# A change to a kernel

A Trainium2 kernel in raw Bass. Each change is traced through the code before it is run; then its result is given, and at the end why.

## The inputs

From the reference program:

~~~python
kernel_name = 'mk_adaln_d1_jaxref_r8_1d7159'
~~~

The reference program's inputs, by name, type and shape:

~~~text
L0_attn_x: float32 [16, 256, 128]
L0_attn_Wq: float32 [128, 128]
L0_attn_Wk: float32 [128, 128]
L0_attn_Wv: float32 [128, 128]
L0_attn_Wo: float32 [128, 128]
L0_ffn_Wqkv: float32 [6, 128, 3072]
L0_ffn_q_scale: float32 [6, 64]
L0_ffn_k_scale: float32 [6, 64]
L0_ffn_Wo: float32 [6, 1024, 128]
L0_ffn_ln_g: float32 [6, 128]
L0_ffn_ln_b: float32 [6, 128]
L0_ffn_W1: float32 [6, 128, 682]
L0_ffn_b1: float32 [6, 682]
L0_ffn_W2: float32 [6, 341, 128]
L0_ffn_b2: float32 [6, 128]
L0_c: float32 [16, 128]
L0_wmod: float32 [128, 768]
~~~

## The kernel

This version passes the check below. Parts that the changes do not touch are left out, as marked.

~~~python
from contextlib import ExitStack
import numpy as np
import concourse.bass as bass
from concourse import mybir
F32 = mybir.dt.float32
BF16 = mybir.dt.bfloat16
ACT = mybir.ActivationFunctionType
ALU = mybir.AluOpType
AX = mybir.AxisListType
P = 128
D = 128
B, S = 16, 256
TPB = S // P
NT = B * TPB
DEPTH = 6
H, DH = 16, 64
INNER = H * DH
PAIRS = H // 2
WIN = 32
WIDE = WIN + P
F = 341
FCH = [(0, 128), (128, 128), (256, 85)]
HPC = 8
CH = HPC * DH
KQ = 4
AT = NT + 1
YT = NT + 2
ST = NT * PAIRS + 2
OT = 2 * NT + 1
FT = 4
NF = NT // FT
MASKED = -1.0e25
EPS = 1e-5
RMS_SCALE = float(D) ** -0.5
POOL_SETUP = 9
QK_SCALE = 8.0
ATT1_SCALE = float(D) ** -0.5
CR = 2
CHUNK_COL = [0, INNER, CH, INNER + CH, 2 * INNER, 2 * INNER + CH]
def build(nc, a_x, a_wq, a_wk, a_wv, a_wo, f_wqkv, f_qs, f_ks, f_wo, f_g, f_b, f_w1, f_b1, f_w2, f_b2,
          c_in, wmod, ident_in, masks_in, center_in, rope_in, out):
    with ExitStack() as ctx:
        def sb(name, shape, dt=F32):
            return ctx.enter_context(nc.sbuf_tensor(name, shape, dt))
        def sem(name):
            return ctx.enter_context(nc.semaphore(name))
        bank = [ctx.enter_context(nc.psum_tensor(f"bank{i}", [P, 512], F32)) for i in range(8)]
        ident = sb("ident", [P, P])
        identb = sb("identb", [P, P], BF16)
        mask_f = sb("mask_f", [P, P + WIDE + P])
# ... lines 51 to 102 left out
        w2 = sb("w2", [P, 3, D])
        lng = sb("lng", [P, 1])
        lnb = sb("lnb", [P, 1])
        lnb_l = sb("lnb_l", [P, P])
        b1r = sb("b1r", [P, 2 * F])
        b2r = sb("b2r", [P, D])
        bias1 = sb("bias1", [P, 2 * F])
        xs = sb("xs", [P, D])
        yT = sb("yT", [P, 2, P + 1])
        sq = sb("sq", [P, 2, CH])
        rc = sb("rc", [P, 2, CH])
        rs = sb("rs", [P, 2, CH])
        rsum = sb("rsum", [P, 2, CH])
        rot = sb("rot", [P, CH])
        n2 = sb("n2", [P, KQ, HPC])
        n2g = sb("n2g", [P, KQ, HPC])
        rn = sb("rn", [P, 2, KQ, HPC])
        qT = sb("qT", [P, 2, 2, PAIRS, P])
        kTe = sb("kTe", [P, PAIRS, P])
        kTo = sb("kTo", [P, PAIRS, WIDE])
        v = sb("v", [P, 2, INNER])
        vt = sb("vt", [WIN, INNER])
        nmax = sb("nmax", [P, 2, 2])
        shift = sb("shift", [P, 2, 2])
        psm = sb("psm", [P, 2, 2])
        pinv = sb("pinv", [P, 2, 2])
# ... lines 129 to 137 left out
        rsf = sb("rsf", [P, 2, FT])
        ha = sb("ha", [P, 2, F])
        hg = sb("hg", [P, 2, F])
        gg = sb("gg", [P, 2, F])
        hm = sb("hm", [P, 2, F])
        hT = sb("hT", [P, 2, 3 * P])
# ... lines 144 to 146 left out
        x_full = sem("x_full")
# ... lines 148 to 150 left out
        rsum_done, guard_done, rn_done, rot_done = (sem(n) for n in ("rsum_done", "guard_done", "rn_done", "rot_done"))
        rot_turned, t_copied, v_done = (sem(n) for n in ("rot_turned", "t_copied", "v_done"))
# ... lines 153 to 159 left out
        f_xs, f_xT, f_yT, f_yc, f_ss, f_var, f_rstd = (
            sem(n) for n in ("f_xs", "f_xT", "f_yT", "f_yc", "f_ss", "f_var", "f_rstd"))
        f_h, f_hb, f_gelu, f_hm, f_hT, f_hTc, f_z = (
            sem(n) for n in ("f_h", "f_hb", "f_gelu", "f_hm", "f_hT", "f_hTc", "f_z"))
        scaled, gated = sem("scaled"), sem("gated")
        G = [bank[0], bank[1]]
        T = bank[2]
        SIM = [bank[3], bank[4]]
        PT = bank[5]
        O = bank[6]
        Z = bank[7]
        FH = [(bank[5], bank[6]), (bank[0], bank[1])]
        FT_B, FYC, FHT, FZ = bank[2], bank[3], bank[4], bank[7]
        N_CONST, N_ATTN, N_FFN = 12, 4, 7
        DA, AA, PA, GA = 26, 12, 7, 4
        def settle(eng):
            eng.wait_ge(pool_setup, POOL_SETUP)
        block = ctx.enter_context(nc.Block())
        @block.sync
        def _(sp):
            x_dram = a_x.rearrange("b (t p) d -> p (b t) d", p=P)
            o_dram = out.rearrange("b (t p) d -> p (b t) d", p=P)
            for dst, src in ((crow[:], c_in), (ident[:], ident_in), (wmod_s[:], wmod), (mask_f[:], masks_in),
                             (w1q[:], a_wq), (w1k[:], a_wk), (w1v[:], a_wv), (w1o[:], a_wo),
                             (center[:], center_in), (rope[:], rope_in)):
                sp.dma_start(dst, src).then_inc(const_in, 16)
            for i in range(2):
                half = slice(i * NT // 2, (i + 1) * NT // 2)
                sp.dma_start(x1[:, half, :], x_dram[:, half, :]).then_inc(const_in, 16)
            with sp.Fori(0, DEPTH) as L:
# ... lines 190 to 193 left out
                sp.dma_start(wo[:], f_wo[bass.ds(L, 1)].rearrange("l (c p) n -> p (l c) n", p=P)).then_inc(attn_w_in, 16)
                sp.dma_start(scales[:, 0, :], f_ks[bass.ds(L, 1)].to_broadcast([P, DH])).then_inc(attn_w_in, 16)
                sp.dma_start(scales[:, 1, :], f_qs[bass.ds(L, 1)].to_broadcast([P, DH])).then_inc(attn_w_in, 16)
                sp.wait_ge(x_full, (L + 1) * B)
                sp.dma_start(w1[:], f_w1[bass.ds(L, 1)].rearrange("l p n -> p (l n)")).then_inc(ffn_w_in, 16)
                sp.dma_start(w2[:, 0:2, :], f_w2[bass.ds(L, 1), 0:2 * P].rearrange("l (c p) n -> p (l c) n", p=P)).then_inc(ffn_w_in, 16)
                sp.dma_start(w2[0:F - 2 * P, 2, :], f_w2[bass.ds(L, 1), 2 * P:F].rearrange("l p n -> p (l n)")).then_inc(ffn_w_in, 16)
                sp.dma_start(lng[:], f_g[bass.ds(L, 1)].rearrange("l p -> p l")).then_inc(ffn_w_in, 16)
                sp.dma_start(lnb[:], f_b[bass.ds(L, 1)].rearrange("l p -> p l")).then_inc(ffn_w_in, 16)
# ... lines 203 to 214 left out
        def _(pool):
            for s in (xs_ready, rsum_done, guard_done, rn_done, rot_done, f_var, f_rstd, f_hm):
                pool.sem_inc(s, CR)
            nc.gpsimd.memset(neg_half[:], -0.5).then_inc(pool_setup, 1)
            nc.gpsimd.memset(eps[:], EPS).then_inc(pool_setup, 1)
            nc.gpsimd.memset(x[:, 0, :], 0.0).then_inc(pool_setup, 1)
            nc.gpsimd.memset(x[:, NT + 1:, :], 0.0).then_inc(pool_setup, 1)
            nc.gpsimd.memset(oT[:], 0.0).then_inc(pool_setup, 1)
            nc.gpsimd.memset(yTf[:, :, :, 0:1], 0.0).then_inc(pool_setup, 1)
            nc.gpsimd.memset(yT[:, :, 0:1], 0.0).then_inc(pool_setup, 1)
            pool.wait_ge(pool_setup, POOL_SETUP - 2)
            nc.gpsimd.memset(qT[0:DH, :, 1], 0.0).then_inc(pool_setup, 1)
            pool.wait_ge(pool_setup, POOL_SETUP - 1)
            nc.gpsimd.memset(qT[DH:P, :, 0], 0.0).then_inc(pool_setup, 1)
            pool.wait_ge(pool_setup, POOL_SETUP)
            with pool.Fori(0, B) as b:
                for half in range(2):
                    pool.wait_ge(m_act, b * AA + (3, AA)[half])
                    nc.gpsimd.tensor_tensor(var1[:], ssq[:], eps[:, 0:TPB], ALU.add).then_inc(m_pool, 1)
                    pool.wait_ge(m_pool, b * GA + (2 * half + 1))
                    nc.gpsimd.tensor_tensor(rstd[:], var1[:], neg_half[:, 0:TPB], ALU.pow).then_inc(m_pool, 1)
            def load_x(tile):
                nc.gpsimd.tensor_copy(xs[:], x[:, tile, :].rearrange("p a d -> p (a d)")).then_inc(xs_ready, 1)
            def rotary_sum(a, c):
                n = a * KQ + c
                pool.wait_ge(prod_done, n + (1 + CR))
                if c % 2 == 0:
                    pool.wait_ge(rot_turned, n + (CR - 1))
                nc.gpsimd.tensor_tensor(rsum[:, c % 2, :], rc[:, c % 2, :], rs[:, c % 2, :], ALU.add).then_inc(rsum_done, 1)
            def norm_factor(a, c, par):
                settle(pool)
                pool.wait_ge(red_done, a * KQ + (c + 1 + CR))
                done = a * KQ + (c + (0 if c % 2 else 2) + CR)
                nc.gpsimd.tensor_scalar(n2g[:, c, :], n2[:, c, :], 1e-24, None, ALU.max).then_inc(guard_done, 1)
                pool.wait_ge(guard_done, done)
                nc.gpsimd.tensor_tensor(rn[:, par, c, :], n2g[:, c, :], neg_half[:], ALU.pow).then_inc(rn_done, 1)
            def rotate(a, following, par):
                for c in (0, 2):
                    rotary_sum(a, c)
                    if c == 0:
                        load_x(following)
                    rotary_sum(a, c + 1)
                    norm_factor(a, c + 1, par)
                    pool.wait_ge(rn_done, a * KQ + (c + 1 + CR))
                    pool.wait_ge(rot_turned, a * KQ + (c + CR))
                    nc.gpsimd.tensor_tensor(
                        rot[:].rearrange("p (h d) -> p h d", d=DH),
                        rsum[:, 1, :].rearrange("p (h d) -> p h d", d=DH),
                        rn[:, par, c + 1, :, None].to_broadcast([P, HPC, DH]), ALU.mult).then_inc(rot_done, 1)
                    norm_factor(a, c, par)
            with pool.Fori(0, DEPTH) as L:
                pool.wait_ge(attn_w_in, (L + 1) * (16 * N_ATTN))
                pool.wait_ge(x_full, (L + 1) * B)
                for i in range(4):
                    s = scales[:, i // 2, :].rearrange("p (x d) -> p x d", x=2)
                    if i % 2:
                        s = s[:, ::-1, :]
                    for t in range(TPB):
                        nc.gpsimd.tensor_tensor(
                            tables[:, i, t, :].rearrange("p (x d) -> p x d", x=2),
                            rope[:, i, t, :].rearrange("p (x d) -> p x d", x=2), s, ALU.mult).then_inc(tables_done, 1)
                load_x(bass.ds(1, 1))
                rotate(L * AT, bass.ds(2, 1), 0)
# ... lines 278 to 280 left out
                def rstd_ffn(k, slot):
                    pool.wait_ge(f_ss, k * FT + (FT + CR))
                    nc.gpsimd.tensor_tensor(vaf[:], ssf[:], eps[:, 0:FT], ALU.add).then_inc(f_var, 1)
                    pool.wait_ge(f_var, k + (1 + CR))
                    nc.gpsimd.tensor_tensor(rsf[:, slot, :], vaf[:], neg_half[:, 0:FT], ALU.pow).then_inc(f_rstd, 1)
                rstd_ffn(L * (NF + 1), 0)
                with pool.Fori(0, NF // 2) as f:
                    for slot in range(2):
                        k = L * (NF + 1) + f * 2 + slot
                        m = (L * NF + f * 2 + slot) * FT
                        for i in range(FT):
                            pool.wait_ge(f_gelu, m + (i + 1 + CR))
                            pool.wait_ge(f_hT, m + (i - 1 + CR))
                            nc.gpsimd.tensor_tensor(hm[:, i % 2, :], ha[:, i % 2, :], gg[:, i % 2, :], ALU.mult).then_inc(f_hm, 1)
                            if i == 1:
                                rstd_ffn(k + 1, 1 - slot)
        @block.scalar
        def _(act):
# ... lines 299 to 327 left out
            def exps(e, g, s, par):
                N = WIDE if par else P
                act.wait_ge(shift_done, e + (s + 1 + CR))
                act.wait_ge(pt_done, g + (s - 1 + CR))
                slot = s % 2
                for h in range(2):
                    c, col = (0 if s < 4 else 2), (2 * s + h) % HPC
                    last = nc.scalar.activation(pr[:, slot, h, 0:N], SIM[slot][:, h * N:(h + 1) * N], ACT.Exp,
                                                scale=rn[:, par, c, col:col + 1], bias=shift[:, slot, h:h + 1],
                                                accum_out=psm[:, slot, h:h + 1])
                last.then_inc(exp_done, 1)
            def pt_copy(g, s, par):
                act.wait_ge(pt_done, g + (s + 1 + CR))
                act.wait_ge(pv_done, g + (s - 1 + CR))
                n = 2 * P + (2 * WIN if par else 0)
                nc.scalar.activation(pT[:, s % 2, 0:n], PT[:, 0:n], ACT.Copy).then_inc(pt_copied, 1)
            def o_copy(pairs, u, w, half):
                act.wait_ge(pv_done, pairs + CR)
                act.wait_ge(wo_done, w + ((0 if half else 1) + CR))
                nc.scalar.activation(oT[:, 4 * half:4 * half + 4, :], O[:].rearrange("p (c t) -> p c t", c=4),
                                     ACT.Copy).then_inc(o_copied, 1)
            def y_copy(y, par):
                if par:
                    act.wait_ge(xT_done, y + (1 + CR))
                    act.wait_ge(yT_ready, y + CR)
                    nc.scalar.activation(yT[64:P, 1, 0:1], yT[64:P, 0, P:P + 1], ACT.Copy)
                else:
                    act.wait_ge(xT_done, y + (1 + CR))
                nc.scalar.activation(yT[0:64, par, 0:P], T[0:64, 0:P], ACT.Copy)
                nc.scalar.activation(yT[64:P, par, 1:P + 1], T[64:P, 0:P], ACT.Copy).then_inc(yT_ready, 1)
            def square(a, c):
                act.wait_ge(chunk_done, a * 6 + (c + 1 + CR))
                act.wait_ge(red_done, a * KQ + (c - 1 + CR))
                nc.scalar.activation(sq[:, c % 2, :], G[c % 2][:], ACT.Square).then_inc(sq_done, 1)
            def t_copy(a, c, par):
# ... lines 363 to 371 left out
                else:
                    dst = kTe[:, half, :]
                nc.scalar.activation(dst, src, ACT.Copy).then_inc(t_copied, 1)
            def v_copy(a, c, par):
                act.wait_ge(chunk_done, a * 6 + (KQ + c + 1 + CR))
                nc.scalar.activation(v[:, par, c * CH:(c + 1) * CH], G[c % 2][:], ACT.Copy).then_inc(v_done, 1)
            def tile(e, b, a, y, w, u, par, batch):
                g = b * PAIRS
# ... lines 380 to 413 left out
            with act.Fori(0, DEPTH) as L:
# ... lines 415 to 434 left out
                def front(k, slot):
                    act.wait_ge(f_xT, k + (1 + CR))
                    turned = FT_B[:].rearrange("p (b t) -> p b t", b=FT // TPB)
                    nc.scalar.activation(yTf[0:64, slot, :, 0:S], turned[0:64], ACT.Copy)
                    nc.scalar.activation(yTf[64:P, slot, :, 1:S + 1], turned[64:P], ACT.Copy).then_inc(f_yT, 1)
                def squares(k):
                    act.wait_ge(f_yc, k + (1 + CR))
                    for i in range(FT):
                        nc.scalar.activation(sqf[:, i, :], FYC[:, i * P:(i + 1) * P], ACT.Square, scale=RMS_SCALE,
                                             accum_out=ssf[:, i:i + 1]).then_inc(f_ss, 1)
                front(L * (NF + 1), 0)
                squares(L * (NF + 1))
                with act.Fori(0, NF // 2) as f:
                    for slot in range(2):
                        k = L * (NF + 1) + f * 2 + slot
                        m = (L * NF + f * 2 + slot) * FT
                        for i in range(FT + 1):
                            if i < FT:
                                act.wait_ge(f_hb, m + (i + 1 + CR))
                                act.wait_ge(f_hm, m + (i - 1 + CR))
                                nc.scalar.activation(gg[:, i % 2, :], hg[:, i % 2, :], ACT.Gelu).then_inc(f_gelu, 1)
                            if i >= 1:
                                act.wait_ge(f_hT, m + (i + CR))
                                nc.scalar.activation(hT[:, (i - 1) % 2, :], FHT[:, 0:3 * P], ACT.Copy).then_inc(f_hTc, 1)
                            if i == 0:
                                front(k + 1, 1 - slot)
                            if i == 1:
                                squares(k + 1)
        @block.vector
        def _(dve):
            for s in (red_done, prod_done, max_done, shift_done, inv_done, norm_done, x_upd, w1g_done, bias_done, f_xs, f_hb):
# ... lines 466 to 468 left out
            dve.wait_ge(const_in, 16 * N_CONST)
            nc.vector.tensor_copy(identb[:], ident[:]).then_inc(dve_setup, 1)
            nc.vector.tensor_copy(masks[:], mask_f[:]).then_inc(dve_setup, 1)
            dve.wait_ge(pe_setup, 1)
            nc.vector.tensor_copy(cT[:], bank[0][:, 0:B]).then_inc(dve_setup, 1)
            dve.wait_ge(act_setup, 1)
            nc.vector.tensor_scalar(cden[:], csig[:], 1.0, None, ALU.add).then_inc(dve_setup, 1)
            dve.wait_ge(dve_setup, 12)
            nc.vector.reciprocal(cinv[:], cden[:]).then_inc(dve_setup, 1)
            dve.wait_ge(dve_setup, 13)
            nc.vector.tensor_tensor(csilu[:], cT[:], cinv[:], ALU.mult).then_inc(dve_setup, 1)
            dve.wait_ge(dve_setup, 14)
            with dve.Fori(0, B) as b:
                tiles = bass.ds(b * TPB, TPB)
                stream = bass.ds(b * TPB + 1, TPB)
                at = b * DA
                def centred(first, src):
                    nc.vector.tensor_reduce(tsum[:], src, AX.X, ALU.add).then_inc(m_dve, 1)
                    dve.wait_ge(m_dve, at + first)
                    nc.vector.tensor_scalar(nmean[:], tsum[:], -1.0 / D, None, ALU.mult).then_inc(m_dve, 1)
                    dve.wait_ge(m_dve, at + (first + 1))
                    nc.vector.tensor_tensor(xc[:], src, nmean[:, :, None].to_broadcast([P, TPB, D]),
                                            ALU.add).then_inc(m_dve, 1)
                nc.vector.tensor_copy(cb_l[:], csilu[:, bass.ds(b, 1)].to_broadcast([P, P])).then_inc(m_dve, 1)
                centred(2, x1[:, tiles, :])
                dve.wait_ge(m_act, b * AA + 1)
                nc.vector.tensor_scalar(mod[:, 1::3, :], mod[:, 1::3, :], 1.0, None, ALU.add)
                nc.vector.tensor_scalar(gate_pos[:], mod[:, 2::3, :], 0.25, None, ALU.max).then_inc(m_dve, 1)
                nc.vector.tensor_scalar(gate_sign[:], mod[:, 2::3, :], 0.0, 2.0, ALU.is_ge, ALU.mult).then_inc(m_dve, 1)
                dve.wait_ge(m_dve, at + 5)
                nc.vector.scalar_tensor_tensor(out=gate_abs[:], in0=mod[:, 2::3, :], scalar=-1.0, in1=gate_pos[:],
                                               op0=ALU.mult, op1=ALU.max).then_inc(m_dve, 1)
                dve.wait_ge(m_dve, at + 7)
                nc.vector.scalar_tensor_tensor(out=ga[:], in0=gate_sign[:, 0, :], scalar=-1.0, in1=gate_abs[:, 0, :],
                                               op0=ALU.add, op1=ALU.mult).then_inc(m_dve, 1)
                nc.vector.scalar_tensor_tensor(out=gb[:, bass.ds(b, 1), :].rearrange("p a d -> p (a d)"), in0=gate_sign[:, 1, :],
                                               scalar=-1.0, in1=gate_abs[:, 1, :], op0=ALU.add, op1=ALU.mult).then_inc(m_dve, 1)
                dve.wait_ge(m_pool, b * GA + 2)
                for t in range(TPB):
                    nc.vector.scalar_tensor_tensor(out=h1[:, t, :], in0=xc[:, t, :], scalar=rstd[:, t:t + 1], in1=mod[:, 1, :],
                                                   op0=ALU.mult, op1=ALU.mult).then_inc(m_dve, 1)
                dve.wait_ge(m_dve, at + 11)
                nc.vector.tensor_tensor(h1s[:], h1[:], mod[:, 0:1, :].to_broadcast([P, TPB, D]), ALU.add).then_inc(m_dve, 1)
                dve.wait_ge(m_pe, b * PA + 3)
                nc.vector.tensor_copy(v1[:], bank[5][:, 0:S].rearrange("p (t d) -> p t d", t=TPB)).then_inc(m_dve, 1)
                dve.wait_ge(m_pe, b * PA + 4)
                nc.vector.tensor_reduce(nm1[:, 0:1], bank[6][:, 0:P], AX.X, ALU.max, negate=True).then_inc(m_dve, 1)
                nc.vector.tensor_reduce(nm1[:, 1:2], bank[6][:, P:P + S], AX.X, ALU.max, negate=True).then_inc(m_dve, 1)
                dve.wait_ge(m_dve, at + 15)
                nc.vector.tensor_scalar(nms1[:], nm1[:], ATT1_SCALE, None, ALU.mult).then_inc(m_dve, 1)
                dve.wait_ge(m_act, b * AA + 8)
                nc.vector.reciprocal(rin1[:], sum1[:]).then_inc(m_dve, 1)
                dve.wait_ge(m_dve, at + 17)
                nc.vector.tensor_scalar(p1[:, 0:P], p1[:, 0:P], rin1[:, 0:1], None, ALU.mult).then_inc(m_dve, 1)
                nc.vector.tensor_scalar(p1[:, P:P + S], p1[:, P:P + S], rin1[:, 1:2], None, ALU.mult).then_inc(m_dve, 1)
                dve.wait_ge(m_pe, b * PA + 7)
                nc.vector.tensor_tensor(att1[:], bank[1][:, 0:S].rearrange("p (t d) -> p t d", t=TPB),
                                        ga[:, None, :].to_broadcast([P, TPB, D]), ALU.mult).then_inc(m_dve, 1)
                dve.wait_ge(m_dve, at + 20)
                nc.vector.tensor_tensor(xn[:], x1[:, tiles, :], att1[:], ALU.add).then_inc(m_dve, 1)
                dve.wait_ge(m_dve, at + 21)
                centred(22, xn[:])
                nc.vector.tensor_copy(x1[:, tiles, :], xn[:])
                dve.wait_ge(m_pool, b * GA + 4)
                for t in range(TPB):
                    nc.vector.scalar_tensor_tensor(out=h1[:, t, :], in0=xc[:, t, :], scalar=rstd[:, t:t + 1], in1=mod[:, 4, :],
                                                   op0=ALU.mult, op1=ALU.mult).then_inc(m_dve, 1)
                dve.wait_ge(m_dve, at + 26)
                nc.vector.tensor_tensor(x[:, stream, :], h1[:], mod[:, 3:4, :].to_broadcast([P, TPB, D]), ALU.add).then_inc(x_full, 1)
            def products(a, c, par):
                dve.wait_ge(sq_done, a * KQ + (c + 1 + CR))
                dve.wait_ge(rsum_done, a * KQ + (c - 1 + CR))
                slot, which = c % 2, 2 - 2 * (c % 2)
                nc.vector.tensor_tensor(rc[:, slot, :].rearrange("p (h d) -> p h d", d=DH),
                                        G[slot][:].rearrange("p (h d) -> p h d", d=DH),
                                        tables[:, which, par:par + 1, :].to_broadcast([P, HPC, DH]), ALU.mult)
                nc.vector.tensor_tensor(
                    rs[:, slot, :].rearrange("p (h x d) -> p h x d", x=2, d=DH // 2),
                    G[slot][:].rearrange("p (h x d) -> p h x d", x=2, d=DH // 2)[:, :, ::-1, :],
                    tables[:, which + 1, par:par + 1, :].to_broadcast([P, HPC, DH]).rearrange("p h (x d) -> p h x d", x=2),
                    ALU.mult).then_inc(prod_done, 1)
            def norms(a, c):
                dve.wait_ge(sq_done, a * KQ + (c + 1 + CR))
                nc.vector.tensor_reduce(n2[:, c, :], sq[:, c % 2, :].rearrange("p (h d) -> p h d", d=DH), AX.X,
                                        ALU.add).then_inc(red_done, 1)
            def maxima(e, s, par):
                N = WIDE if par else P
                dve.wait_ge(sims_done, e + (s + 1 + CR))
                nc.vector.tensor_reduce(nmax[:, s % 2, :], SIM[s % 2][:, 0:2 * N].rearrange("p (h n) -> p h n", h=2), AX.X,
                                        ALU.max, negate=True).then_inc(max_done, 1)
            def shifts(e, a, s, par):
                dve.wait_ge(max_done, e + (s + 1 + CR))
                if s % 4 == 0:
                    dve.wait_ge(rn_done, a * KQ + ((4 if s else 2) + CR))
                c, col = (0 if s < 4 else 2), (2 * s) % HPC
                nc.vector.tensor_tensor(shift[:, s % 2, :], nmax[:, s % 2, :], rn[:, par, c, col:col + 2],
                                        ALU.mult).then_inc(shift_done, 1)
            def inverses(e, s):
                dve.wait_ge(exp_done, e + (s + 1 + CR))
                nc.vector.reciprocal(pinv[:, s % 2, :], psm[:, s % 2, :]).then_inc(inv_done, 1)
            def normalise(e, s, par):
                N = WIDE if par else P
                slot = s % 2
                dve.wait_ge(inv_done, e + (s + 1 + CR))
                for h in range(2):
                    last = nc.vector.tensor_scalar(pr[:, slot, h, 0:N], pr[:, slot, h, 0:N], pinv[:, slot, h:h + 1], None, ALU.mult)
                last.then_inc(norm_done, 1)
            def update(w, at):
                dve.wait_ge(wo_done, w + (1 + CR))
                xt = x[:, at, :].rearrange("p a d -> p (a d)")
                nc.vector.tensor_tensor(xt, Z[:, 0:D], xt, ALU.add).then_inc(x_upd, 1)
            def tile(e, a, w, par, at):
                nxt = 1 - par
                chunk_of = {1: 0, 2: 1, 4: 2, 5: 3}
# ... lines 583 to 595 left out
            with dve.Fori(0, DEPTH) as L:
# ... lines 597 to 610 left out
                normalise(L * ST + NT * PAIRS, 1, 0)
                update(L * (NT + 1) + NT, bass.ds(NT, 1))
                dve.wait_ge(ffn_w_in, (L + 1) * (16 * N_FFN))
                nc.vector.tensor_scalar(w1g[:], w1[:], lng[:, 0:1], None, ALU.mult)
                nc.vector.tensor_copy(lnb_l[:], lnb[:, 0:1].to_broadcast([P, P])).then_inc(w1g_done, 1)
                dve.wait_ge(x_upd, (L + 1) * (NT + 1) + CR)
                dve.wait_ge(bias_mm, L + (1 + CR))
                nc.vector.tensor_tensor(bias1[:, 0:F], bank[5][:, 0:F], b1r[:, 0:F], ALU.add)
                nc.vector.tensor_tensor(bias1[:, F:2 * F], bank[6][:, 0:F], b1r[:, F:2 * F], ALU.add).then_inc(bias_done, 1)
                def front(k, slot, at):
                    nc.vector.tensor_tensor(xbf[:, slot], x[:, at, :], b2r[:, None, :].to_broadcast([P, FT, D]), ALU.add)
                    nc.vector.tensor_copy(xsf[:], x[:, at, :]).then_inc(f_xs, 1)
                front(L * (NF + 1), 0, bass.ds(1, FT))
                with dve.Fori(0, NF // 2) as f:
                    for slot in range(2):
                        k = L * (NF + 1) + f * 2 + slot
                        r = L * NF + f * 2 + slot
                        dve.wait_ge(f_xT, k + (1 + CR))
                        dve.wait_ge(x_full, (L + 1) * B + (f * 2 + slot) * 2)
                        front(k + 1, 1 - slot, bass.ds((f * 2 + slot + 1) * FT + 1, FT))
                        dve.wait_ge(f_rstd, k + (1 + CR))
                        for i in range(FT):
                            dve.wait_ge(f_h, r * FT + (i + 1 + CR))
                            dve.wait_ge(f_hm, r * FT + (i - 1 + CR))
                            ba, bg = FH[i % 2]
                            nc.vector.scalar_tensor_tensor(out=hg[:, i % 2, :], in0=bg[:, 0:F], scalar=rsf[:, slot, i:i + 1],
                                                           in1=bias1[:, F:2 * F], op0=ALU.mult, op1=ALU.add)
                            nc.vector.scalar_tensor_tensor(out=ha[:, i % 2, :], in0=ba[:, 0:F], scalar=rsf[:, slot, i:i + 1],
                                                           in1=bias1[:, 0:F], op0=ALU.mult, op1=ALU.add).then_inc(f_hb, 1)
                        dve.wait_ge(f_z, r + (1 + CR))
                        dve.wait_ge(f_xs, k + (1 + CR))
                        nc.vector.tensor_tensor(x[:, bass.ds((f * 2 + slot) * FT + 1, FT), :], FZ[:].rearrange("p (t d) -> p t d", t=FT),
                                                xbf[:, slot], ALU.add).then_inc(x_full, 2)
            dve.wait_ge(x_full, (DEPTH + 1) * B)
            for i in range(4):
                xv = x[:, 1 + i * NT // 4:1 + (i + 1) * NT // 4, :].rearrange("p (b t) d -> p b t d", t=TPB)
                nc.vector.tensor_tensor(xv, xv, gb[:, i * B // 4:(i + 1) * B // 4, None, :].to_broadcast([P, B // 4, TPB, D]),
                                        ALU.mult).then_inc(scaled, 1)
            for i in range(4):
                part = slice(i * NT // 4, (i + 1) * NT // 4)
                xo = x[:, 1 + i * NT // 4:1 + (i + 1) * NT // 4, :]
                dve.wait_ge(scaled, i + 1)
                nc.vector.tensor_tensor(xo, xo, x1[:, part, :], ALU.add).then_inc(gated, 1)
        @block.tensor
        def _(pe):
# ... lines 656 to 661 left out
            pe.wait_ge(pool_setup, POOL_SETUP)
            nc.tensor.transpose(bank[0][:, 0:B], crow[:], ident[0:B, 0:B]).then_inc(pe_setup, 1)
            with pe.Fori(0, B) as b:
                pe.wait_ge(m_dve, b * DA + 1)
                mm(bank[0][:, 0:3 * D], cb_l[:], wmod_s[:, 0:3 * D], start=True, stop=True)
                mm(bank[1][:, 0:3 * D], cb_l[:], wmod_s[:, 3 * D:6 * D], start=True, stop=True).then_inc(m_pe, 1)
                pe.wait_ge(m_dve, b * DA + 12)
                for t in range(TPB):
# ... lines 670 to 690 left out
                mm(bank[0][:, P:S], v1[:, 0, :], p1T[:, P:2 * P], start=True, stop=False)
                mm(bank[0][:, P:S], v1[:, 1, :], p1T[:, 2 * P:3 * P], start=False, stop=True).then_inc(m_pe, 1)
                pe.wait_ge(m_act, b * AA + 10)
                for t in range(TPB):
                    last = mm(bank[1][:, t * D:(t + 1) * D], o1T[:, t * P:(t + 1) * P], w1o[:], start=True, stop=True)
                last.then_inc(m_pe, 1)
            def x_turn(y):
                pe.wait_ge(xs_ready, y + (1 + CR))
                nc.tensor.transpose(T[:, 0:P], xs[:], ident[:]).then_inc(xT_done, 1)
            def chunk(a, y, c, par):
                if c == 0:
                    pe.wait_ge(yT_ready, y + (1 + CR))
                if c < 2:
                    pe.wait_ge(v_done, a * 2 + (c - 1 + CR))
                else:
                    pe.wait_ge(prod_done, a * KQ + (c - 1 + CR))
                mm(G[c % 2][:], yT[:, par, 0:P], wqkv[:, CHUNK_COL[c]:CHUNK_COL[c] + CH],
                   start=True, stop=True).then_inc(chunk_done, 1)
            def turn(a, c):
                if c % 2 == 0:
                    pe.wait_ge(rsum_done, a * KQ + (c + 1 + CR))
                    src = rsum[:, 0, :]
                else:
                    pe.wait_ge(rot_done, a * 2 + (c // 2 + 1 + CR))
                    src = rot[:]
                for i in range(4):
                    last = nc.tensor.transpose(T[:, i * P:(i + 1) * P], src[:, i * P:(i + 1) * P], ident[:])
                last.then_inc(rot_turned, 1)
            def sims(e, a, s, par, batch):
                if s == 0:
                    pe.wait_ge(t_copied, a * KQ + (2 + CR))
                    if par:
                        pe.wait_ge(ktail_done, batch + (1 + CR))
                if s == 4:
                    pe.wait_ge(t_copied, a * KQ + (4 + CR))
                pe.wait_ge(exp_done, e + (s - 1 + CR))
                N = WIDE if par else P
                kT, mask = (kTo, mask_odd) if par else (kTe, mask_even)
                bk = SIM[s % 2]
                mm(bk[:, 0:2 * N].rearrange("p (h n) -> p h n", h=2), identb[:], mask[:, None, :].to_broadcast([P, 2, N]),
                   start=True, stop=False, skip_group_check=True)
                for h in range(2):
                    last = mm(bk[:, h * N:(h + 1) * N], qT[:, par, h, s, :], kT[:, s, :], start=False, stop=(h == 1),
                              skip_group_check=True)
                last.then_inc(sims_done, 1)
            def p_turn(e, g, s, par):
                pe.wait_ge(norm_done, e + (s + 1 + CR))
                pe.wait_ge(pt_copied, g + (s + CR))
                slot = s % 2
                own = WIN if par else 0
                for h in range(2):
                    last = nc.tensor.transpose(PT[:, h * P:(h + 1) * P], pr[:, slot, h, own:own + P], ident[:])
                if par:
                    for h in range(2):
                        last = nc.tensor.transpose(PT[0:WIN, 2 * P + h * WIN:2 * P + (h + 1) * WIN], pr[0:WIN, slot, h, 0:WIN],
                                                   ident[0:WIN, 0:WIN])
                last.then_inc(pt_done, 1)
# ... lines 748 to 767 left out
            def project(u, w):
                pe.wait_ge(o_copied, u + (1 + CR))
                pe.wait_ge(x_upd, w + CR)
                for c in range(PAIRS):
                    last = mm(Z[:, 0:D], oT[:, c, :], wo[:, c, :], start=(c == 0), stop=(c == PAIRS - 1))
                last.then_inc(wo_done, 1)
            def tile(e, b, a, y, w, u, par, batch):
                g = b * PAIRS
                nxt = 1 - par
                chunk_of = {0: 0, 1: 1, 3: 2, 4: 3, 6: 4, 7: 5}
                for s in range(PAIRS):
                    if s + 2 < PAIRS:
                        sims(e, a - 1, s + 2, par, batch)
                    if s == 5:
                        pe.wait_ge(t_copied, a * KQ + (1 + CR))
                        turn(a, 1)
                    if s in chunk_of:
                        chunk(a, y, chunk_of[s], nxt)
                    p_turn(e, g, s, par)
                    if s + 2 >= PAIRS:
                        sims(e + PAIRS, a, s + 2 - PAIRS, nxt, batch)
                    if s == 0:
                        pe.wait_ge(t_copied, a * KQ + (CR - 1))
                        turn(a - 1, 3)
                    if s == 3:
                        pe.wait_ge(t_copied, a * KQ + CR)
                        x_turn(y + 1)
                    if s == 4:
                        pe.wait_ge(yT_ready, y + (2 + CR))
                        turn(a, 0)
                    if s == 7:
                        pe.wait_ge(t_copied, a * KQ + (2 + CR))
                        turn(a, 2)
                    if s >= 1:
                        outputs(g, a - 1, u, s - 1, par, batch)
                    if s == 2:
                        project(u, w)
                outputs(g, a - 1, u, PAIRS - 1, par, batch)
            with pe.Fori(0, DEPTH) as L:
                pe.wait_ge(x_full, (L + 1) * B)
                pe.wait_ge(attn_w_in, (L + 1) * (16 * N_ATTN))
                x_turn(L * YT)
                for c in range(6):
                    chunk(L * AT, L * YT, c, 0)
                turn(L * AT, 0)
                pe.wait_ge(t_copied, L * (AT * KQ) + (1 + CR))
                turn(L * AT, 1)
                pe.wait_ge(t_copied, L * (AT * KQ) + (2 + CR))
                x_turn(L * YT + 1)
                pe.wait_ge(yT_ready, L * YT + (2 + CR))
# ... lines 818 to 820 left out
                with pe.Fori(0, B) as j:
                    for par in range(2):
                        t = j * 2 + par
                        tile(L * ST + t * PAIRS, L * NT + t, L * AT + t + 1, L * YT + t + 1, L * (NT + 1) + t, L * OT + t * 2, par,
                             L * B + j)
                pe.wait_ge(t_copied, (L + 1) * (AT * KQ) + (CR - 1))
                turn(L * AT + NT, 3)
                project((L + 1) * OT - 1, L * (NT + 1) + NT)
                pe.wait_ge(x_upd, (L + 1) * (NT + 1) + CR)
                pe.wait_ge(exp_done, (L + 1) * ST + CR)
                pe.wait_ge(v_done, (L + 1) * (2 * AT) + CR)
                pe.wait_ge(t_copied, (L + 1) * (KQ * AT) + CR)
                pe.wait_ge(w1g_done, L + (1 + CR))
                for i in range(2):
# ... lines 835 to 841 left out
                def x_turns(k):
                    pe.wait_ge(f_xs, k + (1 + CR))
                    for i in range(FT):
                        last = nc.tensor.transpose(FT_B[:, i * P:(i + 1) * P], xsf[:, i, :], ident[:])
                    last.then_inc(f_xT, 1)
                def centred_rows(k, slot):
                    pe.wait_ge(f_yT, k + (1 + CR))
                    pe.wait_ge(f_ss, k * FT + CR)
                    for i in range(FT):
                        last = mm(FYC[:, i * P:(i + 1) * P], yTf[:, slot, i // TPB, (i % TPB) * P:(i % TPB + 1) * P], center[:],
                                  start=True, stop=True)
                    last.then_inc(f_yc, 1)
                def hidden(m, slot, i):
                    pe.wait_ge(f_hb, m + (i - 1 + CR))
                    for half in (1, 0):
                        last = mm(FH[i % 2][half][:, 0:F], yTf[:, slot, i // TPB, (i % TPB) * P:(i % TPB + 1) * P],
                                  w1c[:, half * F:(half + 1) * F], start=True, stop=True)
                    last.then_inc(f_h, 1)
                x_turns(L * (NF + 1))
                centred_rows(L * (NF + 1), 0)
                with pe.Fori(0, NF // 2) as f:
                    for slot in range(2):
                        k = L * (NF + 1) + f * 2 + slot
                        m = (L * NF + f * 2 + slot) * FT
                        hidden(m, slot, 0)
                        hidden(m, slot, 1)
                        x_turns(k + 1)
                        for i in range(FT):
                            pe.wait_ge(f_hm, m + (i + 1 + CR))
                            pe.wait_ge(f_hTc, m + (i + CR))
                            for c, (at, size) in enumerate(FCH):
                                last = nc.tensor.transpose(FHT[0:size, c * P:(c + 1) * P], hm[:, i % 2, at:at + size], ident[:])
                            last.then_inc(f_hT, 1)
                            if i + 2 < FT:
                                hidden(m, slot, i + 2)
                            if i == 0:
                                centred_rows(k + 1, 1 - slot)
                            pe.wait_ge(f_hTc, m + (i + 1 + CR))
                            if i == 0:
                                pe.wait_ge(x_full, (L + 1) * B + (f * 2 + slot) * 2)
                            for c, (at, size) in enumerate(FCH):
                                last = mm(FZ[:, i * D:(i + 1) * D], hT[0:size, i % 2, c * P:(c + 1) * P], w2[0:size, c, :],
                                          start=(c == 0), stop=(c == 2))
                        last.then_inc(f_z, 1)
def _constants():
    f32 = np.float32
    ident = np.eye(P, dtype=f32)
    q = np.arange(P)[:, None]
    even = np.arange(P)[None, :]
    odd = np.arange(WIDE)[None, :] - WIN
    band = lambda k: np.where((k > q) | (k < q - WIN), f32(MASKED), f32(0))
    masks = np.concatenate([band(even), band(odd), np.where(even > q, f32(MASKED), f32(0))], 1).astype(f32)
    center = (ident - f32(1.0 / D)).astype(f32)
    half = np.arange(0, DH, 2, dtype=f32)
    inv_freq = f32(1.0) / np.power(f32(10000.0), half / f32(DH), dtype=f32)
    t = np.arange(S, dtype=f32)
    freqs = t[:, None] * inv_freq[None, :]
    freqs = np.concatenate([freqs, freqs], -1)
    base = (half + f32(0.4 * DH)) / f32(1.4 * DH)
    power = (t - f32(S // 2)) / f32(WIN // 2)
    scale = np.power(base[None, :], power[:, None], dtype=f32)
    scale = np.concatenate([scale, scale], -1)
    sign = np.where(np.arange(DH) < DH // 2, f32(-1), f32(1))
    cos, sin = np.cos(freqs).astype(f32), np.sin(freqs).astype(f32) * sign
    inv = f32(1.0) / scale
    rope = np.stack([cos * inv, sin * inv, cos * scale * f32(QK_SCALE), sin * scale * f32(QK_SCALE)], 0)
    rope = rope.reshape(4, TPB, P, DH).transpose(2, 0, 1, 3)
    return {"ident": ident, "masks": masks, "center": center, "rope": np.ascontiguousarray(rope.astype(f32))}
_INS = ['L0_attn_x', 'L0_attn_Wq', 'L0_attn_Wk', 'L0_attn_Wv', 'L0_attn_Wo', 'L0_ffn_Wqkv', 'L0_ffn_q_scale',
        'L0_ffn_k_scale', 'L0_ffn_Wo', 'L0_ffn_ln_g', 'L0_ffn_ln_b', 'L0_ffn_W1', 'L0_ffn_b1', 'L0_ffn_W2',
        'L0_ffn_b2', 'L0_c', 'L0_wmod']
def kernel(**inputs):
# ... lines 914 to 918 left out
    for name, a in named:
        arrays[f"in_{name}"] = a
        args.append(nc.dram_tensor(f"in_{name}", a.shape, mybir.dt.from_np(a.dtype), kind="ExternalInput").ap())
    args.append(nc.dram_tensor("out_0", (B, S, D), F32, kind="ExternalOutput").ap())
# ... lines 923 to 926 left out
~~~

## The check

Each version is built for the chip and then run in the instruction-level simulator with its race detector on. The run must end, and the outputs must be finite and agree with the reference within bounds. A version can fail by a data race, a semaphore race, a deadlock, NaN or inf, wrong values, a read of memory that it has not written, or a refusal by the build. The simulator fills memory that was never written with NaN and refuses most reads of bytes that still belong to an earlier tile. The race detector takes semaphore waits and drains, with what follows from them, as order. Queue order serves between TensorE's matmuls and transposes, except in the row-tile case below; on another engine it does not order a compute instruction's write after an earlier compute instruction's read, whatever the distance. It also counts as data races, when nothing orders them, two engines on one PSUM bank and 32-partition quadrant, reads included; two matmuls from different row tiles of one tiling mode into one bank and quadrant; and two Pool instructions in which different Q7 cores both read or both write the same 16 partitions, the cores being counted from each operand's start partition. A wait on an engine's compute instruction covers its earlier compute instructions. Most reads of SBUF or PSUM bytes last written under another tensor's name are refused, padding included.

## Change 1, to the kernel above

~~~diff
--- before.py
+++ after.py
@@ -35,7 +35,7 @@
 POOL_SETUP = 9
 QK_SCALE = 8.0
 ATT1_SCALE = float(D) ** -0.5
-CR = 2
+CR = 4
 CHUNK_COL = [0, INNER, CH, INNER + CH, 2 * INNER, 2 * INNER + CH]
 def build(nc, a_x, a_wq, a_wk, a_wv, a_wo, f_wqkv, f_qs, f_ks, f_wo, f_g, f_b, f_w1, f_b1, f_w2, f_b2,
           c_in, wmod, ident_in, masks_in, center_in, rope_in, out):
@@ -112,8 +112,9 @@
         sq = sb("sq", [P, 2, CH])
         rc = sb("rc", [P, 2, CH])
         rs = sb("rs", [P, 2, CH])
-        rsum = sb("rsum", [P, 2, CH])
-        rot = sb("rot", [P, CH])
+        rsq = sb("rsq", [P, 2, CH])
+        rsk = sb("rsk", [P, CH])
+        rot = sb("rot", [P, 2, CH])
         n2 = sb("n2", [P, KQ, HPC])
         n2g = sb("n2g", [P, KQ, HPC])
         rn = sb("rn", [P, 2, KQ, HPC])
@@ -239,8 +240,8 @@
                 n = a * KQ + c
                 pool.wait_ge(prod_done, n + (1 + CR))
                 if c % 2 == 0:
-                    pool.wait_ge(rot_turned, n + (CR - 1))
-                nc.gpsimd.tensor_tensor(rsum[:, c % 2, :], rc[:, c % 2, :], rs[:, c % 2, :], ALU.add).then_inc(rsum_done, 1)
+                    pool.wait_ge(rot_turned, n + (CR - 3))
+                nc.gpsimd.tensor_tensor(rsk[:] if c % 2 else rsq[:, c // 2, :], rc[:, c % 2, :], rs[:, c % 2, :], ALU.add).then_inc(rsum_done, 1)
             def norm_factor(a, c, par):
                 settle(pool)
                 pool.wait_ge(red_done, a * KQ + (c + 1 + CR))
@@ -256,10 +257,10 @@
                     rotary_sum(a, c + 1)
                     norm_factor(a, c + 1, par)
                     pool.wait_ge(rn_done, a * KQ + (c + 1 + CR))
-                    pool.wait_ge(rot_turned, a * KQ + (c + CR))
+                    pool.wait_ge(rot_turned, a * KQ + (c - 2 + CR))
                     nc.gpsimd.tensor_tensor(
-                        rot[:].rearrange("p (h d) -> p h d", d=DH),
-                        rsum[:, 1, :].rearrange("p (h d) -> p h d", d=DH),
+                        rot[:, c // 2, :].rearrange("p (h d) -> p h d", d=DH),
+                        rsk[:].rearrange("p (h d) -> p h d", d=DH),
                         rn[:, par, c + 1, :, None].to_broadcast([P, HPC, DH]), ALU.mult).then_inc(rot_done, 1)
                     norm_factor(a, c, par)
             with pool.Fori(0, DEPTH) as L:
@@ -450,7 +451,7 @@
                         m = (L * NF + f * 2 + slot) * FT
                         for i in range(FT + 1):
                             if i < FT:
-                                act.wait_ge(f_hb, m + (i + 1 + CR))
+                                act.wait_ge(f_hb, L * (NT + 1) + (f * 2 + slot) * FT + (i + 1 + CR))
                                 act.wait_ge(f_hm, m + (i - 1 + CR))
                                 nc.scalar.activation(gg[:, i % 2, :], hg[:, i % 2, :], ACT.Gelu).then_inc(f_gelu, 1)
                             if i >= 1:
@@ -620,7 +621,18 @@
                 def front(k, slot, at):
                     nc.vector.tensor_tensor(xbf[:, slot], x[:, at, :], b2r[:, None, :].to_broadcast([P, FT, D]), ALU.add)
                     nc.vector.tensor_copy(xsf[:], x[:, at, :]).then_inc(f_xs, 1)
+                def biased(n, k, slot, i):
+                    if i == 0:
+                        dve.wait_ge(f_rstd, k + (1 + CR))
+                    dve.wait_ge(f_h, L * (NT + 2) + n + (1 + CR))
+                    dve.wait_ge(f_hm, L * NT + n + (CR - 1))
+                    ba, bg = FH[i % 2]
+                    nc.vector.scalar_tensor_tensor(out=hg[:, i % 2, :], in0=bg[:, 0:F], scalar=rsf[:, slot, i:i + 1],
+                                                   in1=bias1[:, F:2 * F], op0=ALU.mult, op1=ALU.add)
+                    nc.vector.scalar_tensor_tensor(out=ha[:, i % 2, :], in0=ba[:, 0:F], scalar=rsf[:, slot, i:i + 1],
+                                                   in1=bias1[:, 0:F], op0=ALU.mult, op1=ALU.add).then_inc(f_hb, 1)
                 front(L * (NF + 1), 0, bass.ds(1, FT))
+                biased(0, L * (NF + 1), 0, 0)
                 with dve.Fori(0, NF // 2) as f:
                     for slot in range(2):
                         k = L * (NF + 1) + f * 2 + slot
@@ -628,15 +640,12 @@
                         dve.wait_ge(f_xT, k + (1 + CR))
                         dve.wait_ge(x_full, (L + 1) * B + (f * 2 + slot) * 2)
                         front(k + 1, 1 - slot, bass.ds((f * 2 + slot + 1) * FT + 1, FT))
-                        dve.wait_ge(f_rstd, k + (1 + CR))
-                        for i in range(FT):
-                            dve.wait_ge(f_h, r * FT + (i + 1 + CR))
-                            dve.wait_ge(f_hm, r * FT + (i - 1 + CR))
-                            ba, bg = FH[i % 2]
-                            nc.vector.scalar_tensor_tensor(out=hg[:, i % 2, :], in0=bg[:, 0:F], scalar=rsf[:, slot, i:i + 1],
-                                                           in1=bias1[:, F:2 * F], op0=ALU.mult, op1=ALU.add)
-                            nc.vector.scalar_tensor_tensor(out=ha[:, i % 2, :], in0=ba[:, 0:F], scalar=rsf[:, slot, i:i + 1],
-                                                           in1=bias1[:, 0:F], op0=ALU.mult, op1=ALU.add).then_inc(f_hb, 1)
+                        for i in range(1, FT + 1):
+                            n = (f * 2 + slot) * FT + i
+                            if i < FT:
+                                biased(n, k, slot, i)
+                            else:
+                                biased(n, k + 1, 1 - slot, 0)
                         dve.wait_ge(f_z, r + (1 + CR))
                         dve.wait_ge(f_xs, k + (1 + CR))
                         nc.vector.tensor_tensor(x[:, bass.ds((f * 2 + slot) * FT + 1, FT), :], FZ[:].rearrange("p (t d) -> p t d", t=FT),
@@ -709,10 +718,10 @@
             def turn(a, c):
                 if c % 2 == 0:
                     pe.wait_ge(rsum_done, a * KQ + (c + 1 + CR))
-                    src = rsum[:, 0, :]
+                    src = rsq[:, c // 2, :]
                 else:
                     pe.wait_ge(rot_done, a * 2 + (c // 2 + 1 + CR))
-                    src = rot[:]
+                    src = rot[:, c // 2, :]
                 for i in range(4):
                     last = nc.tensor.transpose(T[:, i * P:(i + 1) * P], src[:, i * P:(i + 1) * P], ident[:])
                 last.then_inc(rot_turned, 1)
@@ -778,9 +787,6 @@
                 for s in range(PAIRS):
                     if s + 2 < PAIRS:
                         sims(e, a - 1, s + 2, par, batch)
-                    if s == 5:
-                        pe.wait_ge(t_copied, a * KQ + (1 + CR))
-                        turn(a, 1)
                     if s in chunk_of:
                         chunk(a, y, chunk_of[s], nxt)
                     p_turn(e, g, s, par)
@@ -795,6 +801,9 @@
                     if s == 4:
                         pe.wait_ge(yT_ready, y + (2 + CR))
                         turn(a, 0)
+                    if s == 5:
+                        pe.wait_ge(t_copied, a * KQ + (1 + CR))
+                        turn(a, 1)
                     if s == 7:
                         pe.wait_ge(t_copied, a * KQ + (2 + CR))
                         turn(a, 2)
@@ -851,38 +860,49 @@
                         last = mm(FYC[:, i * P:(i + 1) * P], yTf[:, slot, i // TPB, (i % TPB) * P:(i % TPB + 1) * P], center[:],
                                   start=True, stop=True)
                     last.then_inc(f_yc, 1)
-                def hidden(m, slot, i):
-                    pe.wait_ge(f_hb, m + (i - 1 + CR))
+                def hidden(n, slot, i):
+                    pe.wait_ge(f_hb, L * (NT + 1) + n + (CR - 1))
                     for half in (1, 0):
                         last = mm(FH[i % 2][half][:, 0:F], yTf[:, slot, i // TPB, (i % TPB) * P:(i % TPB + 1) * P],
                                   w1c[:, half * F:(half + 1) * F], start=True, stop=True)
                     last.then_inc(f_h, 1)
+                def hidden_turn(m, i):
+                    pe.wait_ge(f_hm, m + (i + 1 + CR))
+                    pe.wait_ge(f_hTc, m + (i + CR))
+                    for c, (at, size) in enumerate(FCH):
+                        last = nc.tensor.transpose(FHT[0:size, c * P:(c + 1) * P], hm[:, i % 2, at:at + size], ident[:])
+                    last.then_inc(f_hT, 1)
+                def down(m, i):
+                    pe.wait_ge(f_hTc, m + (i + 1 + CR))
+                    for c, (at, size) in enumerate(FCH):
+                        last = mm(FZ[:, i * D:(i + 1) * D], hT[0:size, i % 2, c * P:(c + 1) * P], w2[0:size, c, :],
+                                  start=(c == 0), stop=(c == 2))
+                    return last
                 x_turns(L * (NF + 1))
                 centred_rows(L * (NF + 1), 0)
+                pe.wait_ge(f_hb, L * (NT + 1) + CR)
+                hidden(0, 0, 0)
+                hidden(1, 0, 1)
                 with pe.Fori(0, NF // 2) as f:
                     for slot in range(2):
                         k = L * (NF + 1) + f * 2 + slot
                         m = (L * NF + f * 2 + slot) * FT
-                        hidden(m, slot, 0)
-                        hidden(m, slot, 1)
+                        n = (f * 2 + slot) * FT
+                        hidden_turn(m, 0)
                         x_turns(k + 1)
-                        for i in range(FT):
-                            pe.wait_ge(f_hm, m + (i + 1 + CR))
-                            pe.wait_ge(f_hTc, m + (i + CR))
-                            for c, (at, size) in enumerate(FCH):
-                                last = nc.tensor.transpose(FHT[0:size, c * P:(c + 1) * P], hm[:, i % 2, at:at + size], ident[:])
-                            last.then_inc(f_hT, 1)
-                            if i + 2 < FT:
-                                hidden(m, slot, i + 2)
-                            if i == 0:
-                                centred_rows(k + 1, 1 - slot)
-                            pe.wait_ge(f_hTc, m + (i + 1 + CR))
-                            if i == 0:
-                                pe.wait_ge(x_full, (L + 1) * B + (f * 2 + slot) * 2)
-                            for c, (at, size) in enumerate(FCH):
-                                last = mm(FZ[:, i * D:(i + 1) * D], hT[0:size, i % 2, c * P:(c + 1) * P], w2[0:size, c, :],
-                                          start=(c == 0), stop=(c == 2))
-                        last.then_inc(f_z, 1)
+                        hidden(n + 2, slot, 2)
+                        hidden_turn(m, 1)
+                        centred_rows(k + 1, 1 - slot)
+                        hidden(n + 3, slot, 3)
+                        pe.wait_ge(x_full, (L + 1) * B + (f * 2 + slot) * 2)
+                        down(m, 0)
+                        hidden_turn(m, 2)
+                        hidden(n + 4, 1 - slot, 0)
+                        down(m, 1)
+                        hidden_turn(m, 3)
+                        down(m, 2)
+                        hidden(n + 5, 1 - slot, 1)
+                        down(m, 3).then_inc(f_z, 1)
 def _constants():
     f32 = np.float32
     ident = np.eye(P, dtype=f32)
~~~

### Trace

1. The diff, in order.
- `CR` goes from 2 to 4: every credited semaphore.
- `rsum [P,2,CH]` becomes `rsq [P,2,CH]` and `rsk [P,CH]`; `rot` gets two slots.
- `rotary_sum`: the `rot_turned` wait becomes `n + (CR - 3)`; the target becomes `rsk` or `rsq[:, c // 2]`.
- `rotate`: the wait becomes `c - 2 + CR`; it reads `rsk` and writes `rot[:, c // 2]`.
- ACT gelu: the `f_hb` wait has base `L * (NT + 1)`.
- DVE: `biased`, one call before the loop, loop indices 1..4.
- PE `turn`: new sources. `turn(a, 1)` moves below `p_turn` at s=5.
- PE FFN: `hidden` on `n`, `hidden_turn`, `down`, two `hidden` calls before the loop, a new order.

2. `CR`. The printed credits are `pool.sem_inc(s, CR)`, and the printed waits on those semaphores carry `CR`. The PE and ACT credit lines and DVE's loop body are left out. The smallest new threshold is `CR - 3` = 1, positive and below the credit 4, so that wait does not block on the first trip. `x_full`, `m_*` and the DMA semaphores carry no credit.

3. Is an `rsq` slot overwritten before its turn has read it? Turns run c=0,1,2,3 per `a`. For c=0 the wait is 4a-3+CR, which means `turn(a-1, 0)` is complete, the reader of `rsq[:, 0]`. For c=2, 4a-1+CR means `turn(a-1, 2)` is complete, the reader of `rsq[:, 1]`. At a=0 the credits meet 1 and 3. Exact.

4. `rot`: c=0 waits 4a-2+CR, so `turn(a-1, 1)` has read slot 0; c=2 waits 4a+CR, so `turn(a-1, 3)` has read slot 1. Layers agree: AT=33 rotations with four turns each, and `turn(L * AT + NT, 3)` follows the loop.

5. `rsk` has one slot, written and read by Pool, and Pool queue order does not protect it. After the write, `norm_factor(a, c+1)` issues `n2g` and waits `guard_done` for it; that wait covers the write before the multiply reads. After the multiply, `norm_factor(a, c)` issues another `n2g` and waits on it: for c=0 the threshold is 4a+2+CR, for c=2 it is 4a+4+CR. Guards are issued for c=1,0,3,2, giving +1..+4, so each wait names that very instruction and covers the multiply. The next `rsk` write follows. The Trainium skill's GPSIMD page says consecutive Pool instructions are no barrier between Q7 cores; here waits stand, and every operand starts at partition 0.

6. Did the tighter `rot_turned` wait also protect `xs` or `rn`? `load_x` follows `prod_done` for (a,0), which follows `sq_done`, `chunk(a, 0)`, `yT_ready` and `xT_done` for the previous `xs` contents. For `rn[:, par]`, `chunk(a, 0)` in tile t sits behind `sims(s=2)`, which waits `exp_done` for that tile's s=0, after the previous tile's exps on ACT. `prod_done` on DVE covers earlier shifts. Both hold without the old wait.

7. Moved `turn(a, 1)`: it still waits `t_copied` 4a+1+CR, so bank 2 is free; `turn(a, 2)` at s=7 waits 4a+2+CR. Could `p_turn(5)` now wait on something behind `turn(a, 1)`? It needs `norm_done` for 5 and `pt_copied` for 4. The ACT and DVE `tile` orders are left out, so a `t_copy(a, 1)` ahead of these cannot be excluded, but nothing printed shows it. Pool's wait on a turn now reaches only to `a-1`, which loosens cycles.

8. FFN counts. NT=32. `biased` runs 1+32=33 times per layer: base `L * (NT + 1)` fits. `hidden` runs 2+32=34 times: `L * (NT + 2)` fits. `f_gelu`, `f_hm`, `f_hT` and `f_hTc` remain 32 per layer on `m`. Gelu n waits `f_hb` n+1, the matching biased; n%2 equals i%2 since FT=4.

9. PSUM banks. `hidden(n)` waits `f_hb` n-1, so biased n-2, the last reader of the same bank pair, is done; `biased(n)` waits `f_h` n+1. First trip: does `hidden(0)` on banks 5/6 race with the DVE bias reads there? `x_turns` waits `f_xs`, issued after them by `front`; that wait covers them. The added `f_hb` wait of 33L+CR covers last layer's biased 32. Last trip: `hidden(33)` on banks 0/1 waits biased 31; nobody reads its result, and next layer's chunks are TensorE too. Biased 32 reads banks 5/6; the next `p_turn` waits `norm_done`, a later DVE instruction.

10. `ha`, `hg`: `biased(n)` waits `f_hm` 32L+n-1, meaning `hm` n-2 is done, and with it gelu n-2. For n=32 that is hm 30, slot 0. For n=0 of the next layer, `f_h` runs through `hidden(0)`'s prologue wait and covers biased 32. `rsf`: each i=0 waits `f_rstd`; the slot is rewritten after f_gelu m+2, behind the old readers. Extra biased 32 uses k=8, whose `rstd_ffn` and `front` already ran, over `x` rows from NT+1, set to zero; eps keeps them finite.

11. `yTf`: `hidden(n+4)` and `hidden(n+5)` read slot 1-slot after `centred_rows(k+1)` waits `f_yT`. ACT rewrites a slot after `f_xT` of `x_turns(k+1)`, issued after all hiddens of k-1; a wait on a TensorE instruction covers earlier ones.

12. `hT`: PE order is turn0, turn1, down0, turn2, down1, turn3, down2, down3. The copy for 2 waits turn2, after down0; the copy for 3 waits turn3, after down1; next trip's copies come after down3. `FHT`: each turn waits the previous copy. `FZ`: `x_full` of the previous group precedes down0. Each down group finishes before another starts; the Trainium skill's PSUM page says first_mm clears bits, not data, so finished columns survive. `f_z` sits on down3's last matmul.

13. Is there a cycle? Take trip k. turn0 needs hm0, from biased n made last trip. x_turns needs DVE `front(k+1)`, after last trip's f_z. hid2 needs biased n. turn1 needs hm1 and copy0; ACT issues gelu1 and copy0 before `squares`, so centred_rows unblocks squares and `rstd_ffn`, then hm2. hid3 needs biased n+1; hid4 biased n+2, which needs hm0; hid5 biased n+3, which needs hm1. Biased n+4 needs hid4, hm2 and rstd(k+1), all before down3. No wait points forward. The prologue is likewise acyclic: rstd(0), hidden(0), biased(0).

14. Operands: partition start 0, f32 throughout, one PSUM tensor input per DVE instruction; Pool touches only SBUF. New names are written before reading. Growth is 4 KiB per partition; the total cannot be formed.

15. Nothing printed fails. The riskiest new access is single-slot `rsk`, closed by `pool.wait_ge(guard_done, done)`; the residue is the unseen ACT order around `turn(a, 1)`, a possible deadlock. The forecast is a pass.

Verdict before the run: it passes the check (chance of passing: 86 in 100).

### Result

The version passed the check.

## Why change 1 passed

A near version failed with a data race:

~~~text
RaceCondition: Single-core race (core 0)
WRITE(hg) without proper synchronization with prior op READ(hg) which is Activation instruction #3006, but this WRITE is only synchronized with Activation instructions through #3005.
Prior Instruction I-1136 : ACT Activation wait:S[f_hm]>=R[Activation_tmp_1133] out=[dt.float32@gg_set:[[682, 128], [1, 341]]] in=[dt.float32@hg_set:[[682, 128], [1, 341]], 0, 1, 0] func=ActivationFunctionType.Gelu  update:S[f_gelu]++1
[cut]
~~~

From that version to this one:

~~~diff
--- before.py
+++ after.py
@@ -452,5 +452,5 @@
                         for i in range(FT + 1):
                             if i < FT:
-                                act.wait_ge(f_hb, m + (i + 1 + CR))
+                                act.wait_ge(f_hb, L * (NT + 1) + (f * 2 + slot) * FT + (i + 1 + CR))
                                 act.wait_ge(f_hm, m + (i - 1 + CR))
                                 nc.scalar.activation(gg[:, i % 2, :], hg[:, i % 2, :], ACT.Gelu).then_inc(f_gelu, 1)
~~~

The place where it could most easily have broken is the gelu wait on `f_hb`. With one `biased` call before the loop and 32 inside it, `f_hb` now grows by 33 per layer, while `m` still counts 32. The line `act.wait_ge(f_hb, L * (NT + 1) + (f * 2 + slot) * FT + (i + 1 + CR))` follows the new count, so gelu n waits for biased n in every layer.

The near version kept `m + (i + 1 + CR)`, which falls L short. In layer 1 the first gelu then waits for 33 beyond `CR`, which layer 0's 33 increments already meet. It may read `hg` slot 0 before that layer's `biased(0)` writes it.

The message shows this: a WRITE(hg) is ordered only through Activation #3005, while the Gelu read is #3006. The likely instance is that first gelu. `biased(0)` waits `f_rstd`, which follows the last `squares` instruction, and the gelu is the next one on ACT. Its `f_hm` wait, 31 plus `CR` there, is already met too. The message does not print the layer.

The deciding rule comes from the code: a wait's base must advance each layer by that semaphore's increments per layer.

On a chip. No chip run of this version is shown, and a pass in the simulator leaves that open.

The trace in hindsight. The forecast was right. Step 8 decided it: 1+32=33 `biased` calls and 2+32=34 `hidden` calls per layer, against 32 for `f_gelu`, `f_hm`, `f_hT` and `f_hTc`. It matched gelu n to biased n, though it did not work out what the old base would have allowed. Step 7 rested on the left-out ACT and DVE `tile` orders, and step 2 on left-out credit lines; the run settles both for the checker, including the possible deadlock around `turn(a, 1)`. Step 14 could not form the space total; the build accepted it.

To carry over. When a software-pipelined loop gains a prologue call inside an outer loop, recount the increments per outer trip for each semaphore, and check that every waiter on every engine uses that semaphore's own base; test the second outer trip, since the first hides the error.
